# A change to a kernel

A Trainium2 kernel in raw Bass. Each change is traced through the code before it is run; then its result is given, and at the end why.

## The inputs

From the reference program:

~~~python
kernel_name = 'mk_gnn_preln_d4_gnn_r32_6e41b1'
~~~

The reference program's inputs, by name, type and shape:

~~~text
x: float32 [3125, 64]
src: int32 [103125]
dst: int32 [103125]
edge_attr_64: float32 [103125, 64]
edge_weight: float32 [103125]
edge_weight_n2: float32 [103125]
L0_gnn_W: float32 [64, 64]
L0_gnn_b: float32 [64]
L0_gnn_eps: float32 []
L1_gnn_W: float32 [64, 64]
L1_gnn_b: float32 [64]
L2_gnn_W: float32 [64, 64]
L2_gnn_b: float32 [64]
L2_gnn_deg_coeff: float32 [2]
L2_gnn_coeff_param: float32 [3]
L2_gnn_scale_param: float32 [1]
L3_gnn_W1: float32 [64, 128]
L3_gnn_b1: float32 [128]
L3_gnn_W2: float32 [128, 64]
L3_gnn_b2: float32 [64]
L3_gnn_bn_gamma: float32 [64]
L3_gnn_bn_beta: float32 [64]
~~~

## The kernel

This version passes the check below. Parts that the changes do not touch are left out, as marked.

~~~python
import numpy as np
import concourse.bass as bass
from concourse import mybir
from contextlib import ExitStack
N = 3125
E = 103125
D = 64
P = 128
HID = 128
NB = -(-N // P)
NP_ = NB * P
GROUP = 8 * P
NG = -(-E // GROUP)
NT = -(-E // P)
TPP = 7
WIN = 8
A = 8
BW = -(-N // A)
NPAIR = -(-N // (WIN * 4 * 2))
NWIN = NPAIR * 8
ROWS = A * BW
NOWHERE = 8191
BATCH = 3
NTP = NT + BATCH
LN_EPS = 1e-5
BN_EPS = 1e-5
COS_EPS = 1e-8
RING = 5
MOST = 2048
def gnn(nc, x_in, src_g, dst_g, src_t, dst_t, dst_n, ew_t, ew2_t, edge_attr,
        w0T, b0, eps0, w1T, b1, w2, b2, deg_coeff, coeff_param, scale_param,
        w3a, b3a, w3b, b3b, bn_gamma, bn_beta, out):
    f32, bf16, f16, i32 = mybir.dt.float32, mybir.dt.bfloat16, mybir.dt.float16, mybir.dt.int32
    ALU, ACT, AX = mybir.AluOpType, mybir.ActivationFunctionType, mybir.AxisListType
    ds = bass.ds
    ctx = ExitStack()
    with ctx:
        def sb(name, shape, dt=f32):
            return ctx.enter_context(nc.sbuf_tensor(name, shape, dt))
        def pb(name, shape):
            return ctx.enter_context(nc.psum_tensor(name, shape, f32))
        def sem(name):
            return ctx.enter_context(nc.semaphore(name))
        table = [nc.dram_tensor(f"node_table{n}", [NP_, D], f32) for n in range(3)]
        base_T = nc.dram_tensor("base_T", [NP_, ROWS], f32)
        count = nc.dram_tensor("count", [NP_, NP_], f16)
        tile_lo_d = nc.dram_tensor("tile_lo_d", [TPP * P], f32)
        tile_hi_d = nc.dram_tensor("tile_hi_d", [TPP * P], f32)
        ranges_d = nc.dram_tensor("ranges_d", [NG, 10], i32)
        deg_d = nc.dram_tensor("deg_d", [NP_], f32)
        inv_norm_d = nc.dram_tensor("inv_norm_d", [NP_], f32)
# ... lines 52 to 58 left out
        ident = sb("ident", [P, P])
# ... lines 60 to 64 left out
        group_lo = sb("group_lo", [NG, 8])
        group_hi = sb("group_hi", [NG, 8])
        group_ends = sb("group_ends", [NG, 2])
        window_row = sb("window_row", [P, 2])
        ends_f = sb("ends_f", [NG, 10])
        ends_i = sb("ends_i", [NG, 10], i32)
        x = sb("x", [P, NB, D])
        h = sb("h", [P, NB, D])
        xc = sb("xc", [P, NB, D])
        hT = sb("hT", [D, NP_])
        acc = sb("acc", [P, NB + 1, P])
        stat = sb("stat", [P, 4, NB])
        rdeg = sb("rdeg", [P, NB])
        deg_rows = sb("deg_rows", [NB, P])
        inv_row = sb("inv_row", [NB, P])
        idx = sb("idx", [P, 2, 8], i32)
        gathered = sb("gathered", [P, 2, 8 * D])
        ea = sb("ea", [P, 2, 8 * D])
        msg_ea = sb("msg_ea", [P, 2, 8, 2 * D])
        onehot = sb("onehot", [P, 2, GROUP])
# ... lines 85 to 90 left out
        deg_out = sb("deg_out", [NWIN // 4, 4, WIN])
        w0 = sb("w0", [D, D])
        w1 = sb("w1", [P, D])
        w2s = sb("w2s", [D, D])
        w3 = sb("w3", [P, HID])
        w3ea = sb("w3ea", [P, HID])
        many = sb("many", [NB, P])
        many_blocks = sb("many_blocks", [NB, 1])
        gather_i = sb("gather_i", [1, 1], i32)
        w3o = sb("w3o", [HID, D])
        b_bc = sb("b_bc", [P, 3, D])
        b3a_c = sb("b3a_c", [HID, 1])
        col64 = sb("col64", [D, 8])
        coef = sb("coef", [P, 24])
        zero_bf = sb("zero_bf", [P, P], bf16)
        zeros = sb("zeros", [P, BW + 1])
        arena = sb("arena", [P, max(NP_ + 4 * RING * BW, NTP * 4 * A // 2)])
        def prep(n, dt=f32):
            v = arena[:, n * TPP * P:(n + 1) * TPP * P]
            return v if dt == f32 else v.bitcast(dt)
        edge_values = arena[:, 0:NTP * 4 * A // 2].bitcast(bf16).rearrange("p (t c a) -> p t c a", c=4, a=A)
        acc_flat = acc[:, :, :].rearrange("p b n -> p (b n)")
        x_flat, h_flat, xc_flat = (t[:, :, :].rearrange("p b d -> p (b d)") for t in (x, h, xc))
        inv_bc = arena[:, 0:NP_]
        rings = arena[:, NP_:NP_ + 4 * RING * BW].rearrange("p (r s w) -> p r s w", r=4, s=RING)
        base_in, clamp_t, pos_t, neg_t = (rings[:, r] for r in range(4))
        count_tiles = arena[:, 0:RING * NP_ // 2].bitcast(f16).rearrange("p (s n) -> p s n", s=RING)
        sums = arena[:, RING * NP_ // 2:RING * NP_ // 2 + NP_]
        h_parts = arena[:, RING * NP_ // 2 + NP_:RING * NP_ // 2 + 3 * NP_ // 2].bitcast(f16).rearrange("p (b c) -> p b c", b=NB)
        stage_count = stage[:, :, :].bitcast(f16)[0:D, :, 0:BW]
        hidden = onehot[:, 0, :].rearrange("p (s n) -> p s n", s=2)
        win_ps = pb("win_ps", [P, 2, 512])
        agg_ps = pb("agg_ps", [P, 2, 512])
        misc = pb("misc", [P, 4, 512])
        misc_flat = misc[:, :, :].rearrange("p a b -> p (a b)")
        cos_ps = [win_ps[:, 0, 0:BW], win_ps[:, 1, 0:BW], agg_ps[:, 0, 0:BW], agg_ps[:, 1, 0:BW], misc[:, 3, 0:BW]]
        prop_ps = misc[0:D, 2, 0:BW]
        sum_ps = [win_ps[:, 0, :], win_ps[:, 1, :], agg_ps[:, 0, :], agg_ps[:, 1, :], misc[:, 0, :], misc[:, 1, :],
                  misc[:, 2, 0:NP_ - 6 * 512]]
        names = ("dst_nat_in edges_in tiles_in coef_in weights_in nodes_in bounds_st bounds_ld ranges_st ranges_ld "
                 "iota_made bounds_ok ranges_ok ident_ok rhs_ones zero_ok prep_sp_z prep_sp "
                 "tables_ok var_ready std_ready h_ready table_st tr_ready tr_taken z_ready mm_ready "
                 "idx_ready msg_added msg_ready oh_ready agg_done agg_taken pass_done "
                 "in_window_ok visit_ready visit_done win_done staged deg_parts_ok "
                 "deg_mm deg_copied deg_st deg_ld rdeg_ok "
                 "wh_ready norm2_ready norm_ready inv_ready inv_tr inv_copied inv_st inv_ld "
                 "cos_ready pn_ready sub_done clamp_ready tb_ready gain_ready prop_done prop_taken "
                 "prop_tr hid_ready hid_act out_ready out_act bn_var bn_std bn_done bn_tr "
                 "x_ready out_st dve_seq act_seq count_pad many_ok many_mm gather_ok acc_cleared "
                 "parts_seq parts_ready count_used sum_done sums_ready").split()
        s = {n: sem(n) for n in names}
        gather_in = [sem(f"gather_in{i}") for i in range(2)]
        group_done = [sem(f"group_done{i}") for i in range(2)]
        ea_in = [sem(f"ea_in{i}") for i in range(2)]
        stage_st = [sem(f"stage_st{i}") for i in range(4)]
        count_ld = [sem(f"count_ld{i}") for i in range(RING)]
        base_ld = [sem(f"base_ld{i}") for i in range(RING)]
        block = ctx.enter_context(nc.Block())
        HALF = [NG - NG // 2, NG // 2]
        TR_GROUPS = -(-NB // 4)
        def bc(ap, axis, n):
            shape = list(ap.shape)
            shape.insert(axis, n)
            return ap.unsqueeze(axis).to_broadcast(shape)
        def masked(eng, value, mask):
            low = nc.s_assert_within(value & mask, 0, mask, skip_runtime_bounds_check_because="it is masked")
            return eng.snap(low)
        def load_ranges(eng, regs, it):
            eng.reg_load(regs, ranges[0:1, ds(it * 10, 10)])
            most = (NB - 1, NB) + 4 * (NT - 1, NT)
            return [eng.snap(r, min_val=0, max_val=m) for r, m in zip(regs, most)]
        def load_choice(eng):
            eng.wait_ge(s["gather_ok"], 1)
            return eng.value_load(gather_i[0:1, 0:1], min_val=0, max_val=NB * P * P)
        @block.sync
        def _(sp):
            sp.dma_start(prep(0, i32), dst_n).then_inc(s["dst_nat_in"], 16)
            sp.dma_start(x[:, 0:NB - 1, :], x_in[0:(NB - 1) * P, :].rearrange("(b p) d -> p b d", p=P)).then_inc(s["nodes_in"], 16)
            sp.wait_ge(s["zero_ok"], 1)
            sp.dma_start(x[0:N - (NB - 1) * P, NB - 1, :], x_in[(NB - 1) * P:N, :]).then_inc(s["nodes_in"], 16)
            for n, (a, dt) in enumerate(((dst_t, i32), (src_t, i32), (dst_g, i32), (ew_t, f32), (ew2_t, f32))):
                sp.dma_start(prep(1 + n, dt)[:, 0:a.shape[1]], a).then_inc(s["tiles_in"], 16)
            sp.dma_start(src_group[:, :], src_g).then_inc(s["edges_in"], 16)
            for n, a in enumerate((deg_coeff, coeff_param, scale_param, eps0)):
                at = (0, 2, 5, 6)[n]
                sp.dma_start(coef[:, at:at + a.shape[1]], a.partition_broadcast(P)).then_inc(s["coef_in"], 16)
            sp.wait_ge(s["bounds_ok"], 1)
            for d, t in ((tile_lo_d, tile_lo), (tile_hi_d, tile_hi)):
                sp.dma_start(d[:].rearrange("(p t) -> p t", t=TPP), t[:, :]).then_inc(s["bounds_st"], 16)
            sp.wait_ge(s["bounds_st"], 32)
            for d, n, g in ((tile_lo_d, 6, group_lo), (tile_hi_d, 7, group_hi)):
                sp.dma_start(prep(n), d[:].rearrange("(o t) -> o t", o=1).partition_broadcast(P)).then_inc(s["bounds_ld"], 16)
                sp.dma_start(g[:, :], d[0:NG * 8].rearrange("(g t) -> g t", t=8)).then_inc(s["bounds_ld"], 16)
            sp.wait_ge(s["ranges_ok"], 1)
# ... lines 185 to 188 left out
            for k in range(4):
                sp.dma_start(base_T[NWIN * WIN + k * rows:NWIN * WIN + (k + 1) * rows, :].rearrange("r (a b) -> (r a) b", a=A),
                             zeros[0:rows * A, 0:BW]).then_inc(stage_st[k], 16)
                sp.dma_start(count[NWIN * WIN + k * rows:NWIN * WIN + (k + 1) * rows, 0:ROWS].rearrange("r (a b) -> r a b", a=A),
                             zeros[0:rows * A, :].bitcast(f16)[:, 0:BW]).then_inc(stage_st[k], 16)
# ... lines 194 to 203 left out
            def store_table(n):
                sp.wait_ge(s["h_ready"], n + 1)
                sp.dma_start(table[(0, 1, None, 2)[n]][:, :].rearrange("(b p) d -> p b d", p=P), h[:, :, :]).then_inc(s["table_st"], 16)
            store_table(0)
            def load_ea(it, first_edge, half):
                sp.wait_ge(s["msg_ready"], it + 1)
                sp.dma_start(ea[:, half, :],
                             edge_attr[ds(first_edge, GROUP), :].rearrange("(p t) d -> p (t d)", p=P)).then_inc(ea_in[half], 16)
            def store_windows(it):
                for k in range(4):
                    sp.wait_ge(s["staged"], it * 4 + k + 3)
                    sp.dma_start(base_T[ds(it * 32 + k * WIN, WIN), :].rearrange("d (a b) -> a d b", a=A),
                                 stage[D:P, k, :]).then_inc(stage_st[k], 16)
                    sp.dma_start(count[ds(it * 32 + k * WIN, WIN), 0:ROWS].rearrange("d (a b) -> a d b", a=A),
                                 stage_count[:, k, :]).then_inc(stage_st[k], 16)
# ... lines 219 to 232 left out
            def source_sums(layer, n):
                with sp.If(gather > 0):
                    store_table(n)
                with sp.Else():
                    with sp.Fori(0, NB // RING) as i:
                        for k in range(RING):
                            sp.wait_ge(s["count_used"], i * RING + layer * NB + k + 1)
                            sp.dma_start_transpose(count_tiles[:, k, :], count[:, ds(i * (RING * P) + k * P, P)]).then_inc(count_ld[k], 16)
                    sp.sem_inc(s["table_st"], 16)
            for k in range(4):
                sp.wait_ge(stage_st[k], 32 * (2 * NPAIR + 1))
            sp.wait_ge(s["count_pad"], 16)
            source_sums(0, 1)
            sp.wait_ge(s["inv_copied"], 1)
            sp.dma_start(inv_norm_d[:].rearrange("(b p) -> b p", p=P), inv_row[:, :]).then_inc(s["inv_st"], 16)
            sp.wait_ge(s["inv_st"], 16)
            sp.dma_start(inv_bc, inv_norm_d[:].rearrange("(o n) -> o n", o=1).partition_broadcast(P)).then_inc(s["inv_ld"], 16)
            with sp.Fori(0, A) as a:
                for k in range(NB):
                    sp.wait_ge(s["gain_ready"], a * NB + k + 1)
                    sp.dma_start(base_in[:, k % RING, :], base_T[k * P:(k + 1) * P, ds(a * BW, BW)]).then_inc(base_ld[k % RING], 16)
            sp.wait_ge(s["prop_done"], A * NB + RING)
            source_sums(1, 3)
            sp.wait_ge(s["x_ready"], 1)
            sp.dma_start(out[0:(NB - 1) * P, :].rearrange("(b p) d -> p b d", p=P), x[:, 0:NB - 1, :]).then_inc(s["out_st"], 16)
            sp.dma_start(out[(NB - 1) * P:N, :], x[0:N - (NB - 1) * P, NB - 1, :]).then_inc(s["out_st"], 16)
            sp.wait_ge(s["out_st"], 32)
        @block.gpsimd
        def _(gp):
            acc_i = acc_flat.bitcast(i32)
            nc.gpsimd.iota(row_of_i[:, :], [[0, 1]], base=0, channel_multiplier=1).then_inc(s["iota_made"], 1)
            nc.gpsimd.iota(acc_i[:, 0:NP_], [[1, NP_]], base=0, channel_multiplier=0).then_inc(s["iota_made"], 1)
            gp.sem_inc(s["tb_ready"], RING)
            gp.wait_ge(s["edges_in"], 16)
            groups = gp.alloc_register("gp_groups")
            gp.reg_mov(groups, 0)
            def gather_group(p, it, half, use):
                if p == 0:
                    gp.wait_ge(s["msg_added"], it + 1)
                else:
                    gp.wait_ge(group_done[half], HALF[half] * p + 1 + use)
                nc.gpsimd.tensor_copy(idx[:, half, :], src_group[:, ds(it * 8, 8)]).then_inc(s["idx_ready"], 1)
                gp.wait_ge(s["idx_ready"], p * NG + it + 1 if isinstance(it, int) else gp.snap(groups, min_val=0) + 1)
                gp.reg_add(groups, groups, 1)
                for j in range(8):
                    nc.gpsimd.indirect_dma_start(
                        gathered[:, half, j * D:(j + 1) * D], None, table[p][:, :],
                        bass.IndirectOffsetOnAxis(ap=idx[:, half, j:j + 1], axis=0)).then_inc(gather_in[half], 16)
            def gather_pass(p):
                gp.wait_ge(s["table_st"], 16 * (p + 1))
                with gp.Fori(0, NG // 2) as i:
                    gather_group(p, i * 2, 0, i)
                    gather_group(p, i * 2 + 1, 1, i)
                gather_group(p, NG - 1, 0, NG // 2)
            gather_pass(0)
            gather = load_choice(gp)
            with gp.If(gather > 0):
                gather_pass(1)
            with gp.Fori(0, A) as a:
                for k in range(NB):
                    gp.wait_ge(base_ld[k % RING], (a * (NB // RING) + k // RING + 1) * 16)
                    gp.wait_ge(s["clamp_ready"], a * NB + k + 1)
                    nc.gpsimd.tensor_tensor(base_in[:, k % RING, :], base_in[:, k % RING, :],
                                            clamp_t[:, k % RING, :], ALU.mult).then_inc(s["tb_ready"], 1)
            with gp.If(gather > 0):
                gather_pass(2)
        @block.scalar
        def _(act):
            done = [0]
            def link(ins):
                done[0] += 1
                ins.then_inc(s["act_seq"], 1)
                act.wait_ge(s["act_seq"], done[0])
            act.sem_inc(s["staged"], 2)
            act.sem_inc(s["msg_ready"], 2)
            def std(n):
                act.wait_ge(s["var_ready"], n + 1)
                nc.scalar.activation(stat[:, 2, :], stat[:, 1, :], ACT.Sqrt).then_inc(s["std_ready"], 1)
            std(0)
            act.wait_ge(s["prep_sp_z"], 1)
            for v in (prep(5)[:, 0:NT], coef[:, 7:8]):
                link(nc.scalar.activation(v, v, ACT.Abs))
                link(nc.scalar.activation(v, v, ACT.Exp, scale=-1.0))
                link(nc.scalar.activation(v, v, ACT.Ln, bias=1.0))
            nc.scalar.activation(coef[:, 2:5], coef[:, 2:5], ACT.Exp).then_inc(s["prep_sp"], 1)
            def take_transposed(n):
                for q in range(TR_GROUPS):
                    w = min(4, NB - 4 * q) * P
                    act.wait_ge(s["tr_ready"], n * TR_GROUPS + q + 1)
                    nc.scalar.copy(hT[:, q * 512:q * 512 + w], misc[0:D, q % 3, 0:w]).then_inc(s["tr_taken"], 1)
            take_transposed(0)
            def relu_group(it, half, use):
                act.wait_ge(ea_in[half], use * 16 + 16)
                act.wait_ge(s["msg_added"], it + 3)
                nc.scalar.copy(msg_ea[:, half, :, D:2 * D], ea[:, half, :].rearrange("p (t d) -> p t d", d=D))
                nc.scalar.activation(msg_ea[:, half, :, 0:D], msg_ea[:, half, :, 0:D], ACT.Relu).then_inc(s["msg_ready"], 1)
            def take_windows(it, first, end):
                for k in range(first, end):
                    act.wait_ge(s["win_done"], it * 4 + k + 1)
                    nc.scalar.copy(deg_parts[:, ds(it * 4 + k, 1)], win_ps[0:D, k % 2, BW:BW + 1])
                    act.wait_ge(stage_st[k], it * 32 + 32)
                    nc.scalar.copy(stage_count[:, k, :], win_ps[0:D, k % 2, 0:BW])
                    nc.scalar.copy(stage[D:P, k, :], win_ps[D:P, k % 2, 0:BW]).then_inc(s["staged"], 1)
# ... lines 336 to 343 left out
            for it in range(2 * NPAIR + 1, NG):
                relu_group(it, it % 2, it // 2)
            act.wait_ge(s["deg_mm"], 1)
            nc.scalar.copy(deg_out[:, :, :].rearrange("w j d -> w (j d)"), win_ps[0:NWIN // 4, 0, 0:4 * WIN]).then_inc(s["deg_copied"], 1)
            gather = load_choice(act)
            def take_sums(layer):
                with act.If(gather > 0):
                    pass
                with act.Else():
                    for j in range(0, 7, 2):
                        act.wait_ge(s["sum_done"], layer * 7 + j + 1)
                        w = sum_ps[j].shape[-1]
                        nc.scalar.copy(sums[:, j * 512:j * 512 + w], sum_ps[j]).then_inc(s["sums_ready"], 1)
            std(1)
            take_transposed(1)
            take_sums(0)
            std(2)
            take_transposed(2)
            act.wait_ge(s["norm2_ready"], 1)
            nc.scalar.activation(stat[:, 1, :], stat[:, 0, :], ACT.Sqrt).then_inc(s["norm_ready"], 1)
            take_transposed(3)
            act.wait_ge(s["inv_tr"], 1)
            nc.scalar.copy(inv_row[:, :], misc[0:NB, 3, 0:P]).then_inc(s["inv_copied"], 1)
            with act.Fori(0, A) as a:
                for k in range(NB):
                    n = a * NB + k
                    act.wait_ge(s["cos_ready"], n + 1)
                    act.wait_ge(s["prop_done"], n + 1)
                    nc.scalar.activation(pos_t[:, k % RING, :], cos_ps[k % RING], ACT.Relu, scale=coef[:, 12:13])
                    nc.scalar.activation(neg_t[:, k % RING, :], cos_ps[k % RING], ACT.Relu, scale=coef[:, 13:14]).then_inc(s["pn_ready"], 1)
                act.wait_ge(s["prop_done"], a * NB + NB + RING)
                nc.scalar.copy(acc_flat[0:D, ds(a * BW, BW)], prop_ps).then_inc(s["prop_taken"], 1)
            std(3)
            take_sums(1)
            for q in range(TR_GROUPS):
                w = min(4, NB - 4 * q) * P
                act.wait_ge(s["hid_ready"], q + 1)
                if q >= 2:
                    act.wait_ge(s["out_ready"], q - 1)
                nc.scalar.activation(hidden[:, q % 2, 0:w], misc[:, q % 2, 0:w], ACT.Relu, bias=b3a_c[:, :]).then_inc(s["hid_act"], 1)
                act.wait_ge(s["out_ready"], q + 1)
                nc.scalar.activation(hT[:, q * 512:q * 512 + w], misc[0:D, 2 + q % 2, 0:w], ACT.Identity, bias=col64[:, 0:1]).then_inc(s["out_act"], 1)
            act.wait_ge(s["bn_var"], 1)
            nc.scalar.activation(col64[:, 5:6], col64[:, 4:5], ACT.Sqrt).then_inc(s["bn_std"], 1)
        @block.vector
        def _(dve):
            done = [0]
            def link(ins):
                done[0] += 1
                ins.then_inc(s["dve_seq"], 1)
                dve.wait_ge(s["dve_seq"], done[0])
# ... lines 395 to 413 left out
            def layernorm_relu(n):
                link(v.tensor_reduce(stat[:, 0, :], x[:, :, :], AX.X, ALU.add))
                link(v.tensor_scalar(stat[:, 0, :], stat[:, 0, :], 1.0 / D, None, ALU.mult))
                link(v.tensor_tensor(xc[:, :, :], x[:, :, :], bc(stat[:, 0, :], 2, D), ALU.subtract))
                link(v.tensor_tensor(h_flat, xc_flat, xc_flat, ALU.mult))
                link(v.tensor_reduce(stat[:, 1, :], h[:, :, :], AX.X, ALU.add))
                v.tensor_scalar(stat[:, 1, :], stat[:, 1, :], 1.0 / D, LN_EPS, ALU.mult, ALU.add).then_inc(s["var_ready"], 1)
                dve.wait_ge(s["std_ready"], n + 1)
                link(v.reciprocal(stat[:, 3, :], stat[:, 2, :]))
                v.scalar_tensor_tensor(h[:, :, :], xc[:, :, :], 0.0, bc(stat[:, 3, :], 2, D), ALU.max, ALU.mult).then_inc(s["h_ready"], 1)
                dve.wait_ge(s["h_ready"], n + 1)
# ... lines 425 to 441 left out
            v.tensor_scalar(coef[:, 9:10], coef[:, 5:6], 0.0, None, ALU.max)
            v.tensor_copy(coef[:, 7:8], coef[:, 5:6]).then_inc(s["prep_sp_z"], 1)
            link(v.tensor_scalar(chunk, src_f, float(BW), None, ALU.is_ge))
            for a in range(2, A):
# ... lines 446 to 451 left out
                link(v.tensor_copy(base_parts[:, :, c], z))
                if c < 2:
                    link(v.tensor_tensor(z, z, base_parts[:, :, c], ALU.subtract))
            link(v.tensor_tensor(coef[:, 7:8], coef[:, 7:8], coef[:, 9:10], ALU.add))
            link(v.tensor_reduce(coef[:, 8:9], coef[:, 2:5], AX.X, ALU.add))
            link(v.reciprocal(coef[:, 8:9], coef[:, 8:9]))
            link(v.tensor_tensor(coef[:, 7:8], coef[:, 7:8], coef[:, 8:9], ALU.mult))
            link(v.tensor_scalar(coef[:, 12:15], coef[:, 2:5], coef[:, 7:8], None, ALU.mult))
            v.tensor_scalar(coef[:, 15:16], coef[:, 6:7], 1.0, None, ALU.add)
            link(v.tensor_scalar(coef[:, 13:14], coef[:, 13:14], -1.0, None, ALU.mult))
            dve.wait_ge(s["bounds_ld"], 64)
            lo_bc, hi_bc, hit, cand = prep(6)[0:NG, 0:NT], prep(7)[0:NG, 0:NT], prep(8)[0:NG, 0:NT], prep(9)[0:NG, 0:NT]
            v.tensor_reduce(group_ends[:, 0:1], group_lo[:, :], AX.X, ALU.min)
            link(v.tensor_reduce(group_ends[:, 1:2], group_hi[:, :], AX.X, ALU.max))
            link(v.tensor_copy(ends_i[:, 0:2], group_ends[:, :]))
            link(v.tensor_scalar(ends_i[:, 0:2], ends_i[:, 0:2], 7, None, ALU.arith_shift_right))
            link(v.tensor_copy(ends_f[:, 0:2], ends_i[:, 0:2]))
            v.tensor_scalar(ends_f[:, 0:1], ends_f[:, 0:1], float(NB - 1), None, ALU.min)
            v.tensor_scalar(ends_f[:, 1:2], ends_f[:, 1:2], 1.0, float(NB), ALU.add, ALU.min)
# ... lines 471 to 493 left out
            dve.sem_inc(s["gain_ready"], RING)
# ... lines 495 to 504 left out
            def take_agg(n, rows, signal):
                sums = acc[0:rows, ds(dve.snap(prev, min_val=0, max_val=NB), 1), :]
                buf = masked(dve, (n + 1), 1)
                dve.wait_ge(s["agg_done"], n + 1)
                dve.wait_ge(s["agg_taken"], n + 1)
                v.tensor_tensor(sums, sums, agg_ps[0:rows, ds(buf, 1), 0:P], ALU.add).then_inc(signal, 1)
            def onehots(it, first, end, rows):
                with dve.Fori(first, end) as b:
                    n = dve.snap(aggs, min_val=0)
                    buf = masked(dve, n, 1)
                    v.tensor_tensor(onehot[:, ds(buf, 1), :].rearrange("p o (t n) -> p (o t) n", t=8),
                                    bc(iota_node[:, ds(b * P, P)], 1, 8),
                                    bc(dst_group[:, ds(it * 8, 8)], 2, P), ALU.is_equal).then_inc(s["oh_ready"], 1)
                    take_agg(n, rows, s["agg_taken"])
                    dve.reg_mov(prev, b)
                    dve.reg_add(aggs, aggs, 1)
# ... lines 521 to 534 left out
            def add_group(it, half, use):
                dve.wait_ge(group_done[half], use + 1)
                dve.wait_ge(gather_in[half], use * P + P)
                dve.wait_ge(ea_in[half], use * 16 + 16)
                v.tensor_tensor(msg_ea[:, half, :, 0:D], gathered[:, half, :].rearrange("p (t d) -> p t d", d=D),
                                ea[:, half, :].rearrange("p (t d) -> p t d", d=D), ALU.add).then_inc(s["msg_added"], 1)
            def group(p, it, half, use, windows):
                r = load_ranges(dve, regs, it)
                onehots(it, r[0], r[1], P if p == 0 else D)
                for k in range(4 if windows else 0):
                    window_visits(it, k, r[2 + 2 * k], r[3 + 2 * k])
                    if k == 0:
                        add_group(it + 1, 1 - half, use + half)
                if p == 0 and not windows and it + 1 < NG:
                    add_group(it + 1, 1 - half, use + half)
# ... lines 550 to 581 left out
            def source_sums(layer):
                with dve.If(gather > 0):
                    v.memset(acc_flat[0:D, :], 0.0).then_inc(s["acc_cleared"], 1)
                    dve.wait_ge(s["acc_cleared"], layer + 1)
                    edge_pass(layer + 1)
                    v.memset(sums[D:P, :], 0.0)
                    v.tensor_copy(sums[0:D, :], acc_flat[0:D, 0:NP_]).then_inc(s["sums_ready"], 7)
                with dve.Else():
                    v.tensor_copy(h_parts[:, :, 0:D], h[:, :, :]).then_inc(s["parts_seq"], 1)
                    dve.wait_ge(s["parts_seq"], 2 * layer + 1)
                    v.tensor_tensor(xc[:, :, :], h[:, :, :], h_parts[:, :, 0:D], ALU.subtract).then_inc(s["parts_seq"], 1)
                    dve.wait_ge(s["parts_seq"], 2 * layer + 2)
                    v.tensor_scalar(h_parts[:, :, D:P], xc[:, :, :], float(MOST), None, ALU.mult).then_inc(s["parts_ready"], 1)
                    for j in range(1, 7, 2):
                        dve.wait_ge(s["sum_done"], layer * 7 + j + 1)
                        v.tensor_copy(sums[:, j * 512:(j + 1) * 512], sum_ps[j]).then_inc(s["sums_ready"], 1)
# ... lines 598 to 603 left out
            layernorm_relu(2)
            dve.wait_ge(s["mm_ready"], 3)
            v.tensor_tensor(h[:, :, :], node_ps, bc(b_bc[:, 2, :], 1, NB), ALU.add).then_inc(s["wh_ready"], 1)
            dve.wait_ge(s["wh_ready"], 1)
            link(v.tensor_tensor(xc_flat, h_flat, h_flat, ALU.mult))
            v.tensor_reduce(stat[:, 0, :], xc[:, :, :], AX.X, ALU.add).then_inc(s["norm2_ready"], 1)
            dve.wait_ge(s["norm_ready"], 1)
            link(v.tensor_scalar(stat[:, 1, :], stat[:, 1, :], 1e-30, None, ALU.max))
            v.reciprocal(stat[:, 2, :], stat[:, 1, :]).then_inc(s["inv_ready"], 1)
            dve.wait_ge(s["inv_ld"], 16)
            def clamp(a, k):
                dve.wait_ge(s["tb_ready"], a * NB + k + 1)
                v.tensor_scalar(clamp_t[:, k % RING, :], inv_bc[:, ds(a * BW, BW)], stat[:, 2, k:k + 1], 1.0 / COS_EPS,
                                ALU.mult, ALU.min).then_inc(s["clamp_ready"], 1)
            def combine(a, k):
                dve.wait_ge(s["pn_ready"], a * NB + k + 1)
                pos = pos_t[:, k % RING, :]
                v.tensor_tensor(pos, pos, neg_t[:, k % RING, :], ALU.subtract).then_inc(s["sub_done"], 1)
                dve.wait_ge(s["tb_ready"], a * NB + k + 1 + RING)
                dve.wait_ge(s["sub_done"], a * NB + k + 1)
                v.tensor_tensor(pos, pos, base_in[:, k % RING, :], ALU.mult).then_inc(s["gain_ready"], 1)
            with dve.Fori(0, A) as a:
                for step in range(NB + 2):
                    if step < NB:
                        clamp(a, step)
                    if step >= 2:
                        combine(a, step - 2)
            link(v.scalar_tensor_tensor(x_flat, h_flat, coef[:, 14:15], x_flat, ALU.mult, ALU.add))
            dve.wait_ge(s["prop_tr"], 1)
            link(v.tensor_tensor(x[:, :, :], x[:, :, :], node_ps, ALU.add))
            layernorm_relu(3)
            source_sums(1)
            dve.wait_ge(s["out_act"], TR_GROUPS)
            nodes, cen, sq = hT[:, 0:N], acc_flat[0:D, 0:N], arena[0:D, 0:N]
            link(v.tensor_reduce(col64[:, 3:4], nodes, AX.X, ALU.add))
            link(v.tensor_scalar(col64[:, 3:4], col64[:, 3:4], 1.0 / N, None, ALU.mult))
# ... lines 640 to 650 left out
        def _(pe):
# ... lines 652 to 656 left out
            pe.sem_inc(s["prop_done"], RING)
# ... lines 658 to 661 left out
            def transpose_nodes(n):
                for q in range(TR_GROUPS):
                    if n * TR_GROUPS + q >= 3:
                        pe.wait_ge(s["tr_taken"], n * TR_GROUPS + max(q - 2, 0))
                    for b in range(4 * q, min(4 * q + 4, NB)):
                        last = nc.tensor.transpose(misc[0:D, q % 3, (b % 4) * P:(b % 4 + 1) * P], h[:, b, :], ident[:, :])
                    last.then_inc(s["tr_ready"], 1)
            def node_product(w):
                for b in range(NB):
                    last = mm(misc_flat[:, b * D:(b + 1) * D], lhsT=hT[:, b * P:(b + 1) * P], rhs=w[:, :], start=True, stop=True)
                last.then_inc(s["mm_ready"], 1)
# ... lines 673 to 715 left out
            def edge_pass(p):
                n_pairs = NPAIR if p == 0 else NG // 2
                with pe.Fori(0, n_pairs) as i:
                    group(p, i * 2, 0, i, p == 0)
                    group(p, i * 2 + 1, 1, i, p == 0)
                for it in range(2 * n_pairs, NG):
                    group(p, it, it % 2, it // 2, False)
# ... lines 723 to 738 left out
            def source_sums(layer):
                with pe.If(gather > 0):
                    edge_pass(layer + 1)
                with pe.Else():
                    pe.wait_ge(s["parts_ready"], layer + 1)
                    pe.wait_ge(s["tr_taken"], (2, 4)[layer] * TR_GROUPS)
                    for j in range(7):
                        w = sum_ps[j].shape[-1]
                        mm(sum_ps[j], lhsT=zero_bf[:, :], rhs=zeros[:, 0:w // 2].bitcast(bf16), start=True, stop=False)
                    with pe.Fori(0, NB // RING) as i:
                        for k in range(RING):
                            pe.wait_ge(count_ld[k], i * 16 + 16 * (NB // RING * layer + 1))
                            for j in range(7):
                                w = sum_ps[j].shape[-1]
                                last = mm(sum_ps[j], lhsT=h_parts[:, ds(i * RING + k, 1), :].rearrange("p o m -> p (o m)"),
                                          rhs=count_tiles[:, k, j * 512:j * 512 + w], start=False, stop=False)
                            last.then_inc(s["count_used"], 1)
                    for j in range(7):
                        mm(sum_ps[j][:, 0:1], lhsT=zero_bf[:, :], rhs=zero_bf[:, 0:1], start=False, stop=True).then_inc(s["sum_done"], 1)
                pe.wait_ge(s["sums_ready"], 7 * layer + 7)
            source_sums(0)
            pe.wait_ge(s["tr_taken"], 2 * TR_GROUPS)
            for b in range(NB):
                mm(misc_flat[:, b * D:(b + 1) * D], lhsT=hT[:, b * P:(b + 1) * P], rhs=w1[0:D, :], start=True, stop=False)
                last = mm(misc_flat[:, b * D:(b + 1) * D], lhsT=sums[:, b * P:(b + 1) * P], rhs=w1[:, :], start=False, stop=True)
            last.then_inc(s["mm_ready"], 1)
            pe.wait_ge(s["h_ready"], 3)
            transpose_nodes(2)
            pe.wait_ge(s["tr_taken"], 3 * TR_GROUPS)
            node_product(w2s)
            pe.wait_ge(s["wh_ready"], 1)
            transpose_nodes(3)
            pe.wait_ge(s["inv_ready"], 1)
            pe.wait_ge(s["tr_taken"], 4 * TR_GROUPS)
            nc.tensor.transpose(misc[0:NB, 3, 0:P], stat[:, 2, :], ident[:, :]).then_inc(s["inv_tr"], 1)
            pe.wait_ge(s["inv_copied"], 1)
            def propagate(a, k):
                if k == 0:
                    pe.wait_ge(s["prop_taken"], a + 1)
                pe.wait_ge(s["gain_ready"], a * NB + k + 1 + RING)
                mm(prop_ps, lhsT=h[:, k, :], rhs=pos_t[:, k % RING, :], start=k == 0, stop=k == NB - 1).then_inc(s["prop_done"], 1)
            pe.sem_inc(s["prop_taken"], 1)
            with pe.Fori(0, A) as a:
                for step in range(NB + 3):
                    if step < NB:
                        mm(cos_ps[step % RING], lhsT=hT[:, step * P:(step + 1) * P], rhs=hT[:, ds(a * BW, BW)],
                           start=True, stop=True).then_inc(s["cos_ready"], 1)
                    if step >= 3:
                        propagate(a, step - 3)
            pe.wait_ge(s["prop_taken"], A + 1)
            for b in range(NB):
                last = nc.tensor.transpose(misc_flat[:, b * D:(b + 1) * D], acc_flat[0:D, b * P:(b + 1) * P], ident[0:D, 0:D])
            last.then_inc(s["prop_tr"], 1)
            source_sums(1)
            for q in range(TR_GROUPS):
                w = min(4, NB - 4 * q) * P
                if q >= 2:
                    pe.wait_ge(s["hid_act"], q - 1)
                mm(misc[:, q % 2, 0:w], lhsT=w3[:, :], rhs=sums[:, q * 512:q * 512 + w], start=True, stop=False)
                mm(misc[:, q % 2, 0:w], lhsT=w3ea[D:P, :], rhs=acc_flat[D:P, q * 512:q * 512 + w], start=False, stop=True).then_inc(s["hid_ready"], 1)
                pe.wait_ge(s["hid_act"], q + 1)
                if q >= 2:
                    pe.wait_ge(s["out_act"], q - 1)
                mm(misc[0:D, 2 + q % 2, 0:w], lhsT=w3o[:, :], rhs=hidden[:, q % 2, 0:w], start=True, stop=True).then_inc(s["out_ready"], 1)
            pe.wait_ge(s["bn_done"], 1)
            for b in range(NB):
                last = nc.tensor.transpose(misc_flat[:, b * D:(b + 1) * D], acc_flat[0:D, b * P:(b + 1) * P], ident[0:D, 0:D])
            last.then_inc(s["bn_tr"], 1)
def _by_group(a, pad=None):
    whole = (NG - 1) * GROUP
    tail = a[E - GROUP:].copy()
    if pad is not None:
        tail[:whole - (E - GROUP)] = pad
    full = np.concatenate([a[:whole], tail])
    return np.ascontiguousarray(full.reshape(NG, P, 8).transpose(1, 0, 2).reshape(P, NG * 8))
def _by_tile(a, pad):
    full = np.full(NT * P, pad, a.dtype)
    full[:E] = a
    return np.ascontiguousarray(full.reshape(NT, P).T)
def _natural(a, pad):
    full = np.full(TPP * P * P, pad, a.dtype)
    full[:E] = a
    return full.reshape(P, TPP * P)
def kernel(x, src, dst, edge_attr_64, edge_weight, edge_weight_n2, L0_gnn_W, L0_gnn_b, L0_gnn_eps,
# ... lines 823 to 846 left out
    args = {k: nc.dram_tensor(f"{k}_dram", a.shape, mybir.dt.from_np(a.dtype), kind="ExternalInput").ap()
            for k, a in inputs.items()}
    out = nc.dram_tensor("out_dram", (N, D), mybir.dt.float32, kind="ExternalOutput").ap()
# ... lines 850 to 853 left out
~~~

## The check

Each version is built for the chip and then run in the instruction-level simulator with its race detector on. The run must end, and the outputs must be finite and agree with the reference within bounds. A version can fail by a data race, a semaphore race, a deadlock, NaN or inf, wrong values, a read of memory that it has not written, or a refusal by the build. The simulator fills memory that was never written with NaN and refuses most reads of bytes that still belong to an earlier tile.

## Change 1, to the kernel above

~~~diff
--- before.py
+++ after.py
@@ -25,6 +25,7 @@
 LN_EPS = 1e-5
 BN_EPS = 1e-5
 COS_EPS = 1e-8
+UNIT = 256.0
 RING = 5
 MOST = 2048
 def gnn(nc, x_in, src_g, dst_g, src_t, dst_t, dst_n, ew_t, ew2_t, edge_attr,
@@ -71,7 +72,7 @@
         x = sb("x", [P, NB, D])
         h = sb("h", [P, NB, D])
         xc = sb("xc", [P, NB, D])
-        hT = sb("hT", [D, NP_])
+        hT_all = sb("hT_all", [P, NP_])
         acc = sb("acc", [P, NB + 1, P])
         stat = sb("stat", [P, 4, NB])
         rdeg = sb("rdeg", [P, NB])
@@ -97,6 +98,8 @@
         many = sb("many", [NB, P])
         many_blocks = sb("many_blocks", [NB, 1])
         gather_i = sb("gather_i", [1, 1], i32)
+        short = sb("short", [P, 1])
+        short_i = sb("short_i", [1, 1], i32)
         w3o = sb("w3o", [HID, D])
         b_bc = sb("b_bc", [P, 3, D])
         b3a_c = sb("b3a_c", [HID, 1])
@@ -117,6 +120,11 @@
         count_tiles = arena[:, 0:RING * NP_ // 2].bitcast(f16).rearrange("p (s n) -> p s n", s=RING)
         sums = arena[:, RING * NP_ // 2:RING * NP_ // 2 + NP_]
         h_parts = arena[:, RING * NP_ // 2 + NP_:RING * NP_ // 2 + 3 * NP_ // 2].bitcast(f16).rearrange("p (b c) -> p b c", b=NB)
+        unit = arena[:, 0:NP_].rearrange("p (b c) -> p b c", b=NB)
+        hT = hT_all[0:D, :]
+        unit_hi = hT_all[:, 0:NP_ // 2].bitcast(f16)
+        unit_lo = hT_all[:, NP_ // 2:NP_].bitcast(f16)
+        unit_hi_lo = onehot[:, :, :].rearrange("p s n -> p (s n)")[:, 0:NP_ // 2].bitcast(f16)
         stage_count = stage[:, :, :].bitcast(f16)[0:D, :, 0:BW]
         hidden = onehot[:, 0, :].rearrange("p (s n) -> p s n", s=2)
         win_ps = pb("win_ps", [P, 2, 512])
@@ -137,6 +145,7 @@
                  "cos_ready pn_ready sub_done clamp_ready tb_ready gain_ready prop_done prop_taken "
                  "prop_tr hid_ready hid_act out_ready out_act bn_var bn_std bn_done bn_tr "
                  "x_ready out_st dve_seq act_seq count_pad many_ok many_mm gather_ok acc_cleared "
+                 "short_ok short_mm clamp_ok unit_ready unit_done "
                  "parts_seq parts_ready count_used sum_done sums_ready").split()
         s = {n: sem(n) for n in names}
         gather_in = [sem(f"gather_in{i}") for i in range(2)]
@@ -159,6 +168,9 @@
             eng.reg_load(regs, ranges[0:1, ds(it * 10, 10)])
             most = (NB - 1, NB) + 4 * (NT - 1, NT)
             return [eng.snap(r, min_val=0, max_val=m) for r, m in zip(regs, most)]
+        def load_clamped(eng):
+            eng.wait_ge(s["clamp_ok"], 1)
+            return eng.value_load(short_i[0:1, 0:1], min_val=0, max_val=P * NB * NB)
         def load_choice(eng):
             eng.wait_ge(s["gather_ok"], 1)
             return eng.value_load(gather_i[0:1, 0:1], min_val=0, max_val=NB * P * P)
@@ -243,10 +255,12 @@
                 sp.wait_ge(stage_st[k], 32 * (2 * NPAIR + 1))
             sp.wait_ge(s["count_pad"], 16)
             source_sums(0, 1)
-            sp.wait_ge(s["inv_copied"], 1)
-            sp.dma_start(inv_norm_d[:].rearrange("(b p) -> b p", p=P), inv_row[:, :]).then_inc(s["inv_st"], 16)
-            sp.wait_ge(s["inv_st"], 16)
-            sp.dma_start(inv_bc, inv_norm_d[:].rearrange("(o n) -> o n", o=1).partition_broadcast(P)).then_inc(s["inv_ld"], 16)
+            clamped = load_clamped(sp)
+            with sp.If(clamped > 0):
+                sp.wait_ge(s["inv_copied"], 1)
+                sp.dma_start(inv_norm_d[:].rearrange("(b p) -> b p", p=P), inv_row[:, :]).then_inc(s["inv_st"], 16)
+                sp.wait_ge(s["inv_st"], 16)
+                sp.dma_start(inv_bc, inv_norm_d[:].rearrange("(o n) -> o n", o=1).partition_broadcast(P)).then_inc(s["inv_ld"], 16)
             with sp.Fori(0, A) as a:
                 for k in range(NB):
                     sp.wait_ge(s["gain_ready"], a * NB + k + 1)
@@ -288,12 +302,14 @@
             gather = load_choice(gp)
             with gp.If(gather > 0):
                 gather_pass(1)
-            with gp.Fori(0, A) as a:
-                for k in range(NB):
-                    gp.wait_ge(base_ld[k % RING], (a * (NB // RING) + k // RING + 1) * 16)
-                    gp.wait_ge(s["clamp_ready"], a * NB + k + 1)
-                    nc.gpsimd.tensor_tensor(base_in[:, k % RING, :], base_in[:, k % RING, :],
-                                            clamp_t[:, k % RING, :], ALU.mult).then_inc(s["tb_ready"], 1)
+            clamped = load_clamped(gp)
+            with gp.If(clamped > 0):
+                with gp.Fori(0, A) as a:
+                    for k in range(NB):
+                        gp.wait_ge(base_ld[k % RING], (a * (NB // RING) + k // RING + 1) * 16)
+                        gp.wait_ge(s["clamp_ready"], a * NB + k + 1)
+                        nc.gpsimd.tensor_tensor(base_in[:, k % RING, :], base_in[:, k % RING, :],
+                                                clamp_t[:, k % RING, :], ALU.mult).then_inc(s["tb_ready"], 1)
             with gp.If(gather > 0):
                 gather_pass(2)
         @block.scalar
@@ -361,18 +377,33 @@
             take_transposed(2)
             act.wait_ge(s["norm2_ready"], 1)
             nc.scalar.activation(stat[:, 1, :], stat[:, 0, :], ACT.Sqrt).then_inc(s["norm_ready"], 1)
-            take_transposed(3)
-            act.wait_ge(s["inv_tr"], 1)
-            nc.scalar.copy(inv_row[:, :], misc[0:NB, 3, 0:P]).then_inc(s["inv_copied"], 1)
-            with act.Fori(0, A) as a:
-                for k in range(NB):
-                    n = a * NB + k
-                    act.wait_ge(s["cos_ready"], n + 1)
-                    act.wait_ge(s["prop_done"], n + 1)
-                    nc.scalar.activation(pos_t[:, k % RING, :], cos_ps[k % RING], ACT.Relu, scale=coef[:, 12:13])
-                    nc.scalar.activation(neg_t[:, k % RING, :], cos_ps[k % RING], ACT.Relu, scale=coef[:, 13:14]).then_inc(s["pn_ready"], 1)
-                act.wait_ge(s["prop_done"], a * NB + NB + RING)
-                nc.scalar.copy(acc_flat[0:D, ds(a * BW, BW)], prop_ps).then_inc(s["prop_taken"], 1)
+            clamped = load_clamped(act)
+            with act.If(clamped > 0):
+                take_transposed(3)
+                act.wait_ge(s["inv_tr"], 1)
+                nc.scalar.copy(inv_row[:, :], misc[0:NB, 3, 0:P]).then_inc(s["inv_copied"], 1)
+                with act.Fori(0, A) as a:
+                    for k in range(NB):
+                        n = a * NB + k
+                        act.wait_ge(s["cos_ready"], n + 1)
+                        act.wait_ge(s["prop_done"], n + 1)
+                        nc.scalar.activation(pos_t[:, k % RING, :], cos_ps[k % RING], ACT.Relu, scale=coef[:, 12:13])
+                        nc.scalar.activation(neg_t[:, k % RING, :], cos_ps[k % RING], ACT.Relu, scale=coef[:, 13:14]).then_inc(s["pn_ready"], 1)
+                    act.wait_ge(s["prop_done"], a * NB + NB + RING)
+                    nc.scalar.copy(acc_flat[0:D, ds(a * BW, BW)], prop_ps).then_inc(s["prop_taken"], 1)
+            with act.Else():
+                for q in range(TR_GROUPS):
+                    at, w = q * 512, min(4, NB - 4 * q) * P
+                    act.wait_ge(s["tr_ready"], 3 * TR_GROUPS + q + 1)
+                    nc.scalar.copy(unit_hi[:, at:at + w], misc[:, q % 3, 0:w])
+                    nc.scalar.copy(unit_hi_lo[0:D, at:at + w], misc[0:D, q % 3, 0:w]).then_inc(s["tr_taken"], 1)
+                with act.Fori(0, A) as a:
+                    for k in range(NB):
+                        act.wait_ge(s["cos_ready"], a * NB + k + 1)
+                        act.wait_ge(s["prop_done"], a * NB + k + 1)
+                        nc.scalar.activation(pos_t[:, k % RING, :], cos_ps[k % RING], ACT.Relu, scale=coef[:, 16:17]).then_inc(s["pn_ready"], 1)
+                    act.wait_ge(s["prop_done"], a * NB + NB + RING)
+                    nc.scalar.copy(acc_flat[0:D, ds(a * BW, BW)], prop_ps).then_inc(s["prop_taken"], 1)
             std(3)
             take_sums(1)
             for q in range(TR_GROUPS):
@@ -458,6 +489,12 @@
             link(v.tensor_tensor(coef[:, 7:8], coef[:, 7:8], coef[:, 8:9], ALU.mult))
             link(v.tensor_scalar(coef[:, 12:15], coef[:, 2:5], coef[:, 7:8], None, ALU.mult))
             v.tensor_scalar(coef[:, 15:16], coef[:, 6:7], 1.0, None, ALU.add)
+            v.tensor_tensor(coef[:, 16:17], coef[:, 12:13], coef[:, 13:14], ALU.subtract)
+            v.tensor_tensor(coef[:, 17:18], coef[:, 12:13], coef[:, 13:14], ALU.min)
+            link(v.tensor_tensor(coef[:, 18:19], coef[:, 12:13], coef[:, 13:14], ALU.is_ge))
+            link(v.tensor_scalar(coef[:, 18:19], coef[:, 18:19], 2.0, -1.0, ALU.mult, ALU.add))
+            v.tensor_scalar(coef[:, 16:17], coef[:, 16:17], 1.0 / UNIT ** 2, None, ALU.mult)
+            link(v.scalar_tensor_tensor(coef[:, 17:18], coef[:, 17:18], 1.0 / UNIT ** 2, coef[:, 18:19], ALU.mult, ALU.mult))
             link(v.tensor_scalar(coef[:, 13:14], coef[:, 13:14], -1.0, None, ALU.mult))
             dve.wait_ge(s["bounds_ld"], 64)
             lo_bc, hi_bc, hit, cand = prep(6)[0:NG, 0:NT], prep(7)[0:NG, 0:NT], prep(8)[0:NG, 0:NT], prep(9)[0:NG, 0:NT]
@@ -610,7 +647,10 @@
             dve.wait_ge(s["norm_ready"], 1)
             link(v.tensor_scalar(stat[:, 1, :], stat[:, 1, :], 1e-30, None, ALU.max))
             v.reciprocal(stat[:, 2, :], stat[:, 1, :]).then_inc(s["inv_ready"], 1)
-            dve.wait_ge(s["inv_ld"], 16)
+            link(v.tensor_scalar(stat[:, 0, :], stat[:, 1, :], COS_EPS ** 0.5 * 1.0001, None, ALU.is_lt))
+            v.tensor_reduce(short[:, :], stat[:, 0, :], AX.X, ALU.add).then_inc(s["short_ok"], 1)
+            dve.wait_ge(s["short_mm"], 1)
+            v.tensor_copy(short_i[:, :], win_ps[0:1, 0, 0:1]).then_inc(s["clamp_ok"], 1)
             def clamp(a, k):
                 dve.wait_ge(s["tb_ready"], a * NB + k + 1)
                 v.tensor_scalar(clamp_t[:, k % RING, :], inv_bc[:, ds(a * BW, BW)], stat[:, 2, k:k + 1], 1.0 / COS_EPS,
@@ -622,12 +662,41 @@
                 dve.wait_ge(s["tb_ready"], a * NB + k + 1 + RING)
                 dve.wait_ge(s["sub_done"], a * NB + k + 1)
                 v.tensor_tensor(pos, pos, base_in[:, k % RING, :], ALU.mult).then_inc(s["gain_ready"], 1)
-            with dve.Fori(0, A) as a:
-                for step in range(NB + 2):
-                    if step < NB:
-                        clamp(a, step)
-                    if step >= 2:
-                        combine(a, step - 2)
+            def weigh(a, k):
+                dve.wait_ge(s["pn_ready"], a * NB + k + 1)
+                pos = pos_t[:, k % RING, :]
+                v.scalar_tensor_tensor(pos, cos_ps[k % RING], coef[:, 17:18], pos, ALU.mult, ALU.add).then_inc(s["sub_done"], 1)
+            def gain(a, k):
+                dve.wait_ge(base_ld[k % RING], (a * (NB // RING) + k // RING + 1) * 16)
+                dve.wait_ge(s["sub_done"], a * NB + k + 1)
+                pos = pos_t[:, k % RING, :]
+                v.tensor_tensor(pos, pos, base_in[:, k % RING, :], ALU.mult).then_inc(s["gain_ready"], 1)
+            clamped = load_clamped(dve)
+            with dve.If(clamped > 0):
+                dve.wait_ge(s["inv_ld"], 16)
+                with dve.Fori(0, A) as a:
+                    for step in range(NB + 2):
+                        if step < NB:
+                            clamp(a, step)
+                        if step >= 2:
+                            combine(a, step - 2)
+            with dve.Else():
+                v.tensor_scalar(stat[:, 3, :], stat[:, 2, :], UNIT, None, ALU.mult).then_inc(s["unit_ready"], 1)
+                dve.wait_ge(s["unit_ready"], 1)
+                for half in (unit[:, :, 0:D], unit[:, :, D:P]):
+                    v.tensor_tensor(half, h[:, :, :], bc(stat[:, 3, :], 2, D), ALU.mult).then_inc(s["unit_ready"], 1)
+                v.tensor_scalar(xc_flat, h_flat, coef[:, 18:19], None, ALU.mult)
+                for q in range(TR_GROUPS):
+                    at, w = q * 512, min(4, NB - 4 * q) * P
+                    dve.wait_ge(s["tr_taken"], 3 * TR_GROUPS + q + 1)
+                    v.tensor_tensor(unit_hi_lo[D:P, at:at + w], misc[D:P, q % 3, 0:w], unit_hi[D:P, at:at + w], ALU.subtract)
+                    v.tensor_tensor(unit_lo[:, at:at + w], misc[:, q % 3, 0:w], unit_hi[:, at:at + w], ALU.subtract).then_inc(s["unit_done"], 1)
+                with dve.Fori(0, A) as a:
+                    for step in range(NB + 1):
+                        if step < NB:
+                            weigh(a, step)
+                        if step >= 1:
+                            gain(a, step - 1)
             link(v.scalar_tensor_tensor(x_flat, h_flat, coef[:, 14:15], x_flat, ALU.mult, ALU.add))
             dve.wait_ge(s["prop_tr"], 1)
             link(v.tensor_tensor(x[:, :, :], x[:, :, :], node_ps, ALU.add))
@@ -766,25 +835,47 @@
             transpose_nodes(2)
             pe.wait_ge(s["tr_taken"], 3 * TR_GROUPS)
             node_product(w2s)
-            pe.wait_ge(s["wh_ready"], 1)
-            transpose_nodes(3)
-            pe.wait_ge(s["inv_ready"], 1)
-            pe.wait_ge(s["tr_taken"], 4 * TR_GROUPS)
-            nc.tensor.transpose(misc[0:NB, 3, 0:P], stat[:, 2, :], ident[:, :]).then_inc(s["inv_tr"], 1)
-            pe.wait_ge(s["inv_copied"], 1)
-            def propagate(a, k):
+            pe.wait_ge(s["short_ok"], 1)
+            mm(win_ps[0:1, 0, 0:1], lhsT=short[:, :], rhs=short[:, :], start=True, stop=True).then_inc(s["short_mm"], 1)
+            def propagate(a, k, wh):
                 if k == 0:
                     pe.wait_ge(s["prop_taken"], a + 1)
                 pe.wait_ge(s["gain_ready"], a * NB + k + 1 + RING)
-                mm(prop_ps, lhsT=h[:, k, :], rhs=pos_t[:, k % RING, :], start=k == 0, stop=k == NB - 1).then_inc(s["prop_done"], 1)
+                mm(prop_ps, lhsT=wh[:, k, :], rhs=pos_t[:, k % RING, :], start=k == 0, stop=k == NB - 1).then_inc(s["prop_done"], 1)
             pe.sem_inc(s["prop_taken"], 1)
-            with pe.Fori(0, A) as a:
-                for step in range(NB + 3):
-                    if step < NB:
-                        mm(cos_ps[step % RING], lhsT=hT[:, step * P:(step + 1) * P], rhs=hT[:, ds(a * BW, BW)],
-                           start=True, stop=True).then_inc(s["cos_ready"], 1)
-                    if step >= 3:
-                        propagate(a, step - 3)
+            clamped = load_clamped(pe)
+            with pe.If(clamped > 0):
+                transpose_nodes(3)
+                pe.wait_ge(s["tr_taken"], 4 * TR_GROUPS)
+                nc.tensor.transpose(misc[0:NB, 3, 0:P], stat[:, 2, :], ident[:, :]).then_inc(s["inv_tr"], 1)
+                pe.wait_ge(s["inv_copied"], 1)
+                with pe.Fori(0, A) as a:
+                    for step in range(NB + 3):
+                        if step < NB:
+                            mm(cos_ps[step % RING], lhsT=hT[:, step * P:(step + 1) * P], rhs=hT[:, ds(a * BW, BW)],
+                               start=True, stop=True).then_inc(s["cos_ready"], 1)
+                        if step >= 3:
+                            propagate(a, step - 3, h)
+            with pe.Else():
+                pe.wait_ge(s["unit_ready"], 3)
+                for q in range(TR_GROUPS):
+                    if q >= 3:
+                        pe.wait_ge(s["tr_taken"], 3 * TR_GROUPS + q - 2)
+                        pe.wait_ge(s["unit_done"], q - 2)
+                    for b in range(4 * q, min(4 * q + 4, NB)):
+                        last = nc.tensor.transpose(misc[:, q % 3, (b % 4) * P:(b % 4 + 1) * P], unit[:, b, :], ident[:, :])
+                    last.then_inc(s["tr_ready"], 1)
+                pe.wait_ge(s["tr_taken"], 4 * TR_GROUPS)
+                pe.wait_ge(s["unit_done"], TR_GROUPS)
+                with pe.Fori(0, A) as a:
+                    for step in range(NB + 3):
+                        if step < NB:
+                            for half, last_half in ((unit_hi, False), (unit_lo, True)):
+                                last = mm(cos_ps[step % RING], lhsT=unit_hi_lo[:, step * P:(step + 1) * P],
+                                          rhs=half[:, ds(a * BW, BW)], start=not last_half, stop=last_half)
+                            last.then_inc(s["cos_ready"], 1)
+                        if step >= 3:
+                            propagate(a, step - 3, xc)
             pe.wait_ge(s["prop_taken"], A + 1)
             for b in range(NB):
                 last = nc.tensor.transpose(misc_flat[:, b * D:(b + 1) * D], acc_flat[0:D, b * P:(b + 1) * P], ident[0:D, 0:D])
~~~

### Trace

1. Hunks in order.
- `UNIT = 256.0` is added.
- `hT` becomes rows 0:64 of `hT_all` [128, 3200].
- `short` and `short_i` are new.
- `unit` is arena columns 0:3200. `unit_hi` and `unit_lo` are f16 views of `hT_all`. `unit_hi_lo` is an f16 view of 1600 fp32 columns of `onehot`.
- Five semaphores: `short_ok short_mm clamp_ok unit_ready unit_done`.
- `load_clamped` is new. SP's `inv_*` DMAs and gpsimd's multiply move under `If(clamped > 0)`.
- ScalarE gets an Else with f16 copies and one Relu per block.
- VectorE gets `coef` 16:19, the short count, `weigh`/`gain`, and an Else.
- TensorE gets a 1x1 product in `win_ps` bank 0 and an Else with transposes and two f16 products per block. `propagate` takes `wh`.

2. Sizes. NB=25, NP_=3200, BW=391, TR_GROUPS=7, NB//RING=5. `hT_all` costs the same bytes per partition as before. `unit_hi` is fp32 columns 0:1600, which is 3200 f16, and `unit_lo` is 1600:3200. `onehot` has 2048 fp32 columns, so 1600 fit. The last `half[:, ds(a * BW, BW)]` ends at 3128. Space growth is a few bytes.

3. Gain algebra. The old value is α·relu(c) − relu(−βc): αc for c>0, βc for c<0. The new one is relu((α−β)c) + s·min(α,β)·c, with `xc` = s·h.
- α≥β, s=1: c>0 gives αc, c<0 gives βc.
- α<β, s=−1: c>0 gives −αc, and c<0 gives (α−β)c − αc = −βc. Multiplied by s these are αc and βc.

The factor 1/UNIT² is in both column 16 and column 17. Column 13 is negated only after the three reads of it. The in-place updates of 16, 17 and 18 follow a `link`. The algebra closes.

4. Does the f16 split give the full product? `unit` holds u twice, in 0:D and D:P, so the transpose puts uᵀ on both partition halves. `unit_hi_lo` has hi on 0:64 and lo on 64:128. The first product is hi·hi+lo·hi, the second hi·lo+lo·lo, with `start=not last_half`. The sum is (hi+lo)². Entries are at most 256, inside f16, and lo for typical entries is well above the subnormal range. Precision is kept.

5. The branch value. `short` is written by `tensor_reduce` after the linked comparison. TensorE waits `short_ok` 1, then writes `win_ps[0:1, 0, 0:1]`. Earlier readers of that bank are behind `pe.wait_ge(s["sums_ready"], 7 * layer + 7)`. VectorE waits `short_mm` and converts into int32 `short_i`; the maximum is 128·25·25=80000, the bound given. All five engines wait `clamp_ok`. TensorE rewrites bank 0 for cos only afterwards. If padded rows have zero norm, the old path is taken, so both paths need to hold.

6. Waits removed on TensorE: `wh_ready` and `inv_ready`. Does `short_ok` cover them? VectorE issues the `wh_ready` add, waits on it, then the reciprocal, then a linked op, then the reduce with `short_ok`. The Trainium skill's VectorE page says a FIFO queue whose next held op starts after the pipe empties; the linked op also lies between reciprocal and reduce, and its completion was waited for. `stat[:, 2, :]` and h are complete. Closed.

7. Python-time counters. `link` inside a branch would leave `dve_seq` or `act_seq` short on the other path. The new Else bodies never use `link`. The counts shared between branches: `tr_ready` and `tr_taken` both go 21 to 28, `cos_ready`, `pn_ready`, `sub_done`, `gain_ready` and `prop_done` rise by 200, `prop_taken` by 8. Later `(2, 4)[layer] * TR_GROUPS` = 28 is met.

8. Transposes in Else. `unit_ready`: 1, then two halves, 3; TensorE waits 3. q=0,1,2 use banks 0,1,2, whose `node_ps` data VectorE consumed before `wh_ready`. q=3 reuses bank 0: waits `tr_taken` 22 and `unit_done` 1, both readers of q=0. q=6 waits 25 and 4, the readers of q=3, with w=128. Do ScalarE and VectorE read one bank together? VectorE at q waits `tr_taken` 21+q+1, given by ScalarE's second copy of q; ScalarE is then at q+1, another bank. No collision.

9. Old contents under the new views. `hT` was last read by `node_product(w2s)`, before the new transposes on TensorE. VectorE waited `mm_ready` 3. `onehot` readers are matmuls of an earlier pass, and ScalarE writes only after `tr_ready`. `unit` covers count tiles whose reads ended before `mm_ready` 2. Every row and column of the three f16 views is written: ScalarE writes all 128 partitions of `unit_hi` and rows 0:64 of `unit_hi_lo`; VectorE writes the rest. `unit_done` 7 and `tr_taken` 28 gate the first cos product.

10. SP no longer passes the `inv_*` chain. Its first `base_in` loads hit arena 3200:5155. Count tiles lay there, and `clamp_ok` follows the TensorE product issued after them. `unit` ends at 3200, so there is no overlap. `pos_t` 7110:9065 overlaps `sums` from 8000, whose reads came before `mm_ready` 2.

11. Main loop, global index n. ScalarE relu(n) waits `prop_done` n+1 with 5 preset, so propagate(n−5) is done. weigh(n) waits `pn_ready` n+1. gain(n) is issued after weigh(n+1), waiting `sub_done` and `base_ld`. a=0,k=0 needs 16; k=24 needs 80; a=7,k=24 needs 640, five loads per slot per a. SP reload n waits `gain_ready` n+1, preset 5, so gain(n−5) released the slot. Each slot has one load in flight.

12. Is cos bank n%5 overwritten while `weigh` reads it? Before cos(5) TensorE ran propagate(1), which waits gain(1), later than weigh(0). For cos(12): propagate(8), weigh(7) done. At a=1, step 0, all 25 propagates of a=0 are done. VectorE reads a bank only after ScalarE's read of it. `prop_ps` is misc bank 2, outside the five cos banks.

13. Circular wait? Propagate(s−3) needs gain(s−3), issued after weigh(s−2), needing cos(s−2), already issued, and relu(s−2), needing propagate(s−7). At the end step 25 does only gain(24). Progress holds.

14. `xc`: written before the group loop, and read by TensorE after `gain_ready` from later VectorE ops. It is rewritten by `layernorm_relu(3)` after `prop_tr`. h stays intact for the `coef` 14 update. Gpsimd skips its loop and goes on to a possible `gather_pass(2)`, whose conditions are unchanged.

15. Operand rules. `weigh` and the subtractions have one PSUM input each, with SBUF outputs. Both matmul operands are f16, as in the count product. Partition starts are 0 or 64, matching between inputs. The `mm` definition is in lines left out.

16. Weighing. No fault was found. The riskiest access is VectorE's extra read of `cos_ps` in `weigh`, closed by `pe.wait_ge(s["gain_ready"], a * NB + k + 1 + RING)` in the preceding propagate. The forecast is that the version passes; the remaining risk lies in left-out lines.

Verdict before the run: it passes the check (chance of passing: 84 in 100).

### Result

The version passed the check.

## Why change 1 passed

A near version failed with a data race:

~~~text
PsumBankConflict: PSUM bank conflict (core 0): DVE READ(misc) and the earlier Activation READ(misc) both use PSUM bank 4, partitions 0-31, and nothing orders them: the earlier instruction is Activation instruction #1417 and engine DVE is only synchronized with Activation instructions through #1416.
Prior Instruction I-1620 : ACT TensorCopy out=[dt.float16@onehot_set:[[4096, 64], [1, 512]]] in=[dt.float32@misc_set:[[2048, 64], [1, 512]]]  update:S[tr_taken]++1
[cut]
~~~

From that version to this one:

~~~diff
--- before.py
+++ after.py
@@ -146,5 +146,5 @@
                  "prop_tr hid_ready hid_act out_ready out_act bn_var bn_std bn_done bn_tr "
                  "x_ready out_st dve_seq act_seq count_pad many_ok many_mm gather_ok acc_cleared "
-                 "short_ok short_mm clamp_ok unit_ready hi_ready unit_done "
+                 "short_ok short_mm clamp_ok unit_ready unit_done "
                  "parts_seq parts_ready count_used sum_done sums_ready").split()
         s = {n: sem(n) for n in names}
@@ -396,5 +396,5 @@
                     at, w = q * 512, min(4, NB - 4 * q) * P
                     act.wait_ge(s["tr_ready"], 3 * TR_GROUPS + q + 1)
-                    nc.scalar.copy(unit_hi[:, at:at + w], misc[:, q % 3, 0:w]).then_inc(s["hi_ready"], 1)
+                    nc.scalar.copy(unit_hi[:, at:at + w], misc[:, q % 3, 0:w])
                     nc.scalar.copy(unit_hi_lo[0:D, at:at + w], misc[0:D, q % 3, 0:w]).then_inc(s["tr_taken"], 1)
                 with act.Fori(0, A) as a:
@@ -689,5 +689,5 @@
                 for q in range(TR_GROUPS):
                     at, w = q * 512, min(4, NB - 4 * q) * P
-                    dve.wait_ge(s["hi_ready"], q + 1)
+                    dve.wait_ge(s["tr_taken"], 3 * TR_GROUPS + q + 1)
                     v.tensor_tensor(unit_hi_lo[D:P, at:at + w], misc[D:P, q % 3, 0:w], unit_hi[D:P, at:at + w], ALU.subtract)
                     v.tensor_tensor(unit_lo[:, at:at + w], misc[:, q % 3, 0:w], unit_hi[:, at:at + w], ALU.subtract).then_inc(s["unit_done"], 1)
~~~

The place most likely to break is the transposed group in `misc[:, q % 3, ...]`, which ScalarE reads twice and VectorE also reads. `dve.wait_ge(s["tr_taken"], 3 * TR_GROUPS + q + 1)` keeps it right: that increment sits on ScalarE's second copy. The wait on 21+q+1 therefore puts both copies of group q before VectorE's reads. ScalarE can then go only to other banks, because TensorE refills bank q % 3 only after `unit_done`.

In the near version VectorE waited `hi_ready`, incremented by the first copy. The message fits: VectorE is synchronized through Activation #1416, and the prior instruction is #1417, a `TensorCopy` of 64 partitions into `onehot_set` carrying `tr_taken`. That is the second copy. PSUM bank 4 is `misc` bank 0, after two banks each of `win_ps` and `agg_ps`. The full 512 width limits q to 0 or 3; the message does not say which. VectorE's side is a read of `misc` on partitions 0-31. The subtraction into `unit_hi_lo[D:P, ...]` reads only partitions 64 to 127, so of the two in the group loop it is the one into `unit_lo`, which reads all 128.

The deciding rule is in the message and the Trainium skill's PSUM page: two engines may not touch one bank and quadrant at once, reads against reads included. The page reports `PSUM_COLLISION` and wrong data for that on trn2; neither version was run on a chip.

The trace in hindsight. Step 8 decided it: VectorE waits 21+q+1, given by the second copy, and TensorE's refills wait for both readers (22 and 1 at q=3, 25 and 4 at q=6). These recount correctly. Step 16 ranks the `cos_ps` read as riskiest; the near version broke at the `misc` read instead, which step 8 had closed.

Step 6 misattributes: "VectorE page says a FIFO queue". The FIFO statement stands in the PSUM and TensorE pages; the VectorE page describes pipe emptying and held instructions, and warns that the DRAIN does not make a same-engine read-after-write safe. The conclusion survives through the linked op.

Step 15 leaves `mm` to unseen lines; the pass settles that doubt for the simulator. The near version's message names a float16 copy into `onehot_set`, which stands only in ScalarE's Else, and none of the lines that differ touches the branch value. The run therefore speaks for the Else bodies, and the clamped path is not settled.

To carry over. When a second engine starts reading a PSUM bank that another engine reads in several instructions, check that its wait counts the last of those reads, not just the one that produced the data it needs.
